# A change to a kernel

A Trainium2 kernel in raw Bass. Each change is traced through the code before it is run; then its result is given, and at the end why.

## The inputs

The reference program's inputs, by name, type and shape:

~~~text
L0_attn_a_x: float32 [8, 512, 128]
L0_attn_a_Wq: float32 [128, 128]
L0_attn_a_bq: float32 [128]
L0_attn_a_Wk: float32 [128, 128]
L0_attn_a_bk: float32 [128]
L0_attn_a_Wv: float32 [128, 128]
L0_attn_a_bv: float32 [128]
L0_attn_a_Wo: float32 [128, 128]
L0_attn_a_bo: float32 [128]
L0_attn_a_decay_param: float32 []
L0_attn_b_Wq: float32 [128, 128]
L0_attn_b_bq: float32 [128]
L0_attn_b_Wk: float32 [128, 128]
L0_attn_b_bk: float32 [128]
L0_attn_b_Wv: float32 [128, 128]
L0_attn_b_bv: float32 [128]
L0_attn_b_Wo: float32 [128, 128]
L0_attn_b_bo: float32 [128]
L0_attn_b_head_mask: float32 [16]
L0_ffn_centroids: float32 [8, 128]
L0_ffn_ln_g: float32 [8, 128]
L0_ffn_ln_b: float32 [8, 128]
L0_ffn_w1: float32 [8, 512, 128]
L0_ffn_b1: float32 [8, 512]
L0_ffn_w2: float32 [8, 128, 512]
L0_ffn_b2: float32 [8, 128]
~~~

## The kernel

This version passes the check below. Parts that the changes do not touch are left out, as marked.

~~~python
import concourse.bass as bass
from concourse import mybir
from contextlib import ExitStack
F32 = mybir.dt.float32
F32R = mybir.dt.float32r
I32 = mybir.dt.int32
ALU = mybir.AluOpType
ACT = mybir.ActivationFunctionType
AX = mybir.AxisListType
D = 128
B, S = 8, 512
C = S // 128
NT = B * C
E, F = 8, 512
FC = F // 128
TILES = NT + E - 1
H, HD = 16, 8
G = 4
SETS = H // G
# ... lines 20 to 24 left out
def wait(eng, sem, per, b):
    if isinstance(b, int) and b < 0:
        return
    eng.wait_ge(sem, per * (b + 1))
def at_least(eng, sem, value):
    if isinstance(value, int) and value <= 0:
        return
    eng.wait_ge(sem, value)
def apart(eng, sem, value, passed):
    if isinstance(value, int) and value <= 0:
        return
    eng.wait_ge(sem, value)
    eng.sem_inc(passed, 1)
class Round:
    def __init__(self, b, half, par):
        self.b, self.half, self.par = b, half, par
# ... lines 41 to 60 left out
def hybrid(nc, x_in, Wq_a, bq_a, Wk_a, bk_a, Wv_a, bv_a, Wo_a, bo_a, decay,
# ... lines 62 to 64 left out
    with ctx:
        def sb(name, shape, dt=F32, c=ctx):
            return c.enter_context(nc.sbuf_tensor(name, shape, dt))
        early = ExitStack()
        held = []
        def sem(name):
            if held is None:
                return ctx.enter_context(nc.semaphore(name))
            held.append(early.enter_context(nc.semaphore(name)))
            return held[-1]
        PS = ctx.enter_context(nc.psum_tensor("PS", [128, 8, 512], F32))
        bank = [PS[:, i, :] for i in range(8)]
        quad = [b_.rearrange("p (c d) -> p c d", c=C) for b_ in bank]
        sorted_x = nc.dram_tensor("sorted_x", [TILES * 128, D], F32, kind="Internal").ap()
        sorted_y = nc.dram_tensor("sorted_y", [TILES * 128, D], F32, kind="Internal").ap()
        dve_passed, pool_passed, sp_passed = (ctx.enter_context(nc.semaphore(n))
                                              for n in ("dve_passed", "pool_passed", "sp_passed"))
        X = sb("X", [128, NT, D])
        XH = sb("XH", [128, NT, D])
        AFF = sb("AFF", [128, NT, E])
# ... lines 85 to 92 stand in the diff
        ID = CON[:, 0:128]
        LOW = CON[:, 128:256]
# ... lines 95 to 102 left out
        ONES = sb("ONES", [128, 128])
# ... lines 104 to 107 left out
        WB = sb("WB", [128, 4, D])
        REP = sb("REP", [128, 4, D])
# ... lines 110 to 115 stand in the diff
            W1U = sb("W1U", [128, 2, F], c=c0)
            B1E = sb("B1E", [128, E, FC], c=c0)
            B1R = sb("B1R", [128, 2, FC, D], c=c0)
            B2R = sb("B2R", [128, E, D], c=c0)
            SM = sb("SMALL", [61, D], c=c0)
            HM = sb("HM", [1, H], c=c0)
            u_mask, u_maskv = sem("u_mask"), sem("u_maskv")
            WBN = sb("WBN", [128, 4, D], c=c0)
            DT = sb("DT", [128, 4], c=c0)
            u_con, u_small, u_w, u_rep, u_b2 = (sem("u_" + n) for n in ("con", "small", "w", "rep", "b2"))
            u_w1n = [sem(f"u_w1n{i}") for i in range(2)]
            u_w2n = [sem(f"u_w2n{i}") for i in range(2)]
            u_col, u_colv, u_wbt, u_wbv = sem("u_col"), sem("u_colv"), sem("u_wbt"), sem("u_wbv")
            u_w1t, u_w1u, u_w1g, u_w2t, u_w2v = (sem("u_" + n) for n in ("w1t", "w1u", "w1g", "w2t", "w2v"))
            u_b1, u_b1e, u_b1r, u_c2, u_c2v = (sem("u_" + n) for n in ("b1", "b1e", "b1r", "c2", "c2v"))
            u_dec, u_e, u_ones, u_zero, u_xz = (sem("u_" + n) for n in ("dec", "e", "ones", "zero", "xz"))
            ZERO = sb("ZERO", [128, D], c=c0)
            block = c0.enter_context(nc.Block())
            @block.sync
            def _(sp):
                sp.dma_start(CON[:, :], consts).then_inc(u_con, 16)
# ... lines 137 to 145 stand in the diff
                    wait(sp, u_w1t, 1, r.b - 2)
# ... lines 147 to 154 left out
                sp.dma_start(sorted_x.rearrange("(t p) d -> p t d", p=128),
                             ZERO[:, :][:, None, :].broadcast_to([128, TILES, D])).then_inc(u_xz, 16)
                sp.wait_ge(u_xz, 16)
            @block.scalar
            def _(act):
                for k, w in enumerate((Wq_a, Wk_a, Wv_a, Wo_a)):
                    act.dma_start(WA[:, k, :], w).then_inc(u_w, 16)
                for k, v in enumerate((bv_a, bo_a, bv_b, bo_b)):
                    act.dma_start(REP[:, k, :], v[None, :].broadcast_to([128, D])).then_inc(u_rep, 16)
                act.dma_start(B2R[:, :, :], b2[None, :, :].broadcast_to([128, E, D])).then_inc(u_b2, 16)
                act.dma_start(DT[:, 0:1], decay[None, :].broadcast_to([128, 1])).then_inc(u_rep, 16)
# ... lines 166 to 172 stand in the diff
                    act.wait_ge(u_w1t, r.b + 1)
                    wait(act, u_b1, 1, r.b - 2)
                    wait(act, u_w1g, 1, r.b - 2)
                    nc.scalar.copy(W1U[:, r.par, :], bank[r.par][:, :]).then_inc(u_w1u, 1)
                    act.wait_ge(u_w2t, r.b + 1)
                    nc.scalar.copy(W2T[:, ds(r.b, 1), :, :].rearrange("p e c d -> p (e c) d"),
                                   quad[2 + r.par]).then_inc(u_w2v, 1)
                rounds(act, 0, 2, 8, 7, take)
            @block.gpsimd
            def _(pool):
                nc.gpsimd.memset(ONES[:, :], 1.0).then_inc(u_ones, 1)
                pool.wait_ge(u_mask, 16)
                nc.gpsimd.tensor_copy(SM[0:1, :].rearrange("o (h d) -> o h d", h=H),
                                      HM[:, :, None].broadcast_to([1, H, HD])).then_inc(u_maskv, 1)
                nc.gpsimd.memset(ZERO[:, :], 0.0).then_inc(u_zero, 1)
            @block.vector
            def _(dve):
                dve.wait_ge(u_col, 1)
                nc.vector.tensor_copy(COL[:, :], bank[0][:, 0:61]).then_inc(u_colv, 1)
# ... lines 192 to 201 left out
                def fold(r):
# ... lines 203 to 213 left out
                    nc.vector.tensor_copy(B1R[:, r.par, :, :],
                                          b1e[:, :, None].broadcast_to([128, FC, D])).then_inc(u_b1r, 1)
# ... lines 216 to 224 left out
            def _(pe):
                pe.wait_ge(u_con, 16)
                pe.wait_ge(u_small, 128)
                pe.wait_ge(u_maskv, 1)
                nc.tensor.transpose(bank[0][:, 0:61], SM[:, :], ID[0:61, 0:61]).then_inc(u_col, 1)
# ... lines 230 to 234 left out
                pe.wait_ge(u_wbv, 2)
# ... lines 236 to 263 left out
        with ExitStack() as c1:
# ... lines 265 to 283 left out
            x_here = [sem(f"a_x_here{i}") for i in range(2)]
            (stats, aggr, veps, rstd, u_done, xbo, uT, uTv, q_mm, qv, qd, k_mm, ke, kr, kt, v_mm, vv,
             s_mm, sm, kT_mm, kp, U_mm, mem, r_mm, rtv, o_mm, x1, stats1, aggr1, chain1, rstd1, u1, base,
             u1T_mm, u1Tv, aff_mm, affv) = (sem("a_" + n) for n in (
                 "stats aggr veps rstd u xbo uT uTv q qv qd k ke kr kt v vv s sm kT kp U mem r rtv o x1 "
                 "stats1 aggr1 chain1 rstd1 u1 base u1T u1Tv aff affv").split())
            block = c1.enter_context(nc.Block())
            LO, HI, END = 3, 7, 9
            @block.sync
            def _(sp):
                def load(r):
                    wait(sp, x_here[r.par], 16, r.half - 1)
                    sp.dma_start(X[:, ds(C * r.b, C), :],
                                 x_in[ds(r.b, 1), :, :].rearrange("o (c p) d -> p (o c) d", p=128)
                                 ).then_inc(x_here[r.par], 16)
                rounds(sp, 0, 2, 8, 7, load)
            @block.vector
            def _(dve):
# ... lines 302 to 345 left out
                def step(t):
# ... lines 347 to 367 left out
                    if t.within(B):
# ... lines 369 to 374 left out
                        dve.wait_ge(v_mm, r.b + 1)
                        nc.vector.tensor_tensor(V[r.par][:, :, :], quad[3],
                                                BVA[:, None, :].broadcast_to([128, C, D]), ALU.add).then_inc(vv, 1)
# ... lines 378 to 390 left out
            def _(pool):
# ... lines 392 to 438 left out
            def _(act):
                def step(t):
                    if t.within(B):
                        r = t
                        act.wait_ge(uT, r.b + 1)
                        wait(act, v_mm, 1, r.b - 2)
                        nc.scalar.copy(UT[r.par][:, :], bank[0][:, :]).then_inc(uTv, 1)
                    if (t + -1).within(B):
# ... lines 447 to 449 left out
                        nc.scalar.mul(KP[r.par][:, :, :], quad[3], DEC[:, 128:129]).then_inc(kp, 1)
                    if t.within(B):
# ... lines 452 to 455 left out
                        nc.scalar.activation(QT[r.par][:, :], bank[1][:, :], ACT.Identity, bias=BQA).then_inc(qv, 1)
                        act.wait_ge(k_mm, r.b + 1)
                        wait(act, kt, 1, r.b - 2)
                        nc.scalar.activation(KE[r.par][:, :], bank[2][:, :], ACT.Exp, bias=BKA).then_inc(ke, 1)
                        nc.scalar.activation(KR[r.par][:, :], bank[2][:, :], ACT.Relu, bias=BKA).then_inc(kr, 1)
                    if (t + -1).within(B):
# ... lines 462 to 464 left out
                        nc.scalar.copy(RT[r.par][:, :], bank[5][:, :]).then_inc(rtv, 1)
                    if (t + -2).within(B):
# ... lines 467 to 469 left out
                        nc.scalar.copy(U1T[r.par][:, :], bank[0][:, :]).then_inc(u1Tv, 1)
                rounds(act, 0, LO, HI, END, step)
            @block.tensor
            def _(pe):
                def step(t):
# ... lines 475 to 519 left out
                    if f.within(B):
# ... lines 521 to 524 left out
                        i.then_inc(v_mm, 1)
# ... lines 526 to 553 left out
        if upto == 1:
            with ExitStack() as cd:
                dd = sem("dd")
                block = cd.enter_context(nc.Block())
                @block.sync
                def _(sp):
                    for k, t in enumerate((X[:, :, :], XH[:, :, :])):
                        sp.dma_start(dbg[k].rearrange("(t p) d -> p t d", p=128), t).then_inc(dd, 16)
                    sp.dma_start(dbg[2, :, 0:8].rearrange("(t p) d -> p t d", p=128), AFF[:, :, :]).then_inc(dd, 16)
                    sp.dma_start(dbg[2, 0:128, 8:72], W1T[:, 3, 0:64]).then_inc(dd, 16)
                    sp.dma_start(dbg[2, 128:256, 8:72], C2[:, 3, 0:64]).then_inc(dd, 16)
# ... lines 565 to 572 stand in the diff
                EQ = sb(f"EQ{tag}", [128, NT, E], c=c)
                KEY = sb(f"KEY{tag}", [128, NT, E], c=c)
# ... lines 575 to 588 left out
                amax, exd, onehot, counts, chain, pos = (sem(f"r{tag}_{n}") for n in
                                                         ("amax", "exd", "onehot", "counts", "chain", "pos"))
                idx_here, xs_here = sem(f"r{tag}_idx"), sem(f"r{tag}_xs")
                sent = [sem(f"r{tag}_sent{i}") for i in range(2)]
                block = c.enter_context(nc.Block())
                code = CODE[:, None, :].broadcast_to([128, NT, E])
                @block.vector
                def _(dve):
# ... lines 597 to 631 left out
                    link(nc.vector.tensor_tensor(CMP[:, :, :], ROW39[0:1, :, None].broadcast_to([1, TILES, E - 1]),
                                                 CUM[0:1, None, 0:E - 1].broadcast_to([1, TILES, E - 1]),
# ... lines 634 to 636 left out
                    dve.wait_ge(pos, 1)
                    def stage(r):
# ... lines 639 to 644 stand in the diff
                    nc.scalar.activation(EX[:, :], AM[:, :], ACT.Exp, scale=-1.0).then_inc(exd, 1)
                    def stage(r):
                        at_least(act, sent[r.par], 16 * C * r.half)
                        nc.scalar.copy(XS[r.par][:, :, :], XH[:, ds(C * r.b, C), :]).then_inc(xs_here, 1)
                    rounds(act, 0, 2, 8, 7, stage)
                @block.tensor
                def _(pe):
                    pe.wait_ge(onehot, 1)
                    oh = OH[:, :, :].rearrange("p e t -> p (e t)")
                    nc.tensor.matmul(bank[0][:, 0:E * NT], LOW, oh, start=True, stop=True)
                    nc.tensor.matmul(bank[1][:, 0:E * NT], ONES[:, :], oh, start=True, stop=True).then_inc(counts, 1)
                @block.gpsimd
                def _(pool):
                    def send(r):
                        pool.wait_ge(idx_here, r.b + 1)
                        apart(pool, xs_here, r.b + 1, pool_passed)
                        for c_ in range(C):
                            nc.gpsimd.indirect_dma_start(
                                sorted_x, bass.IndirectOffsetOnAxis(ap=IDX[r.par][:, c_:c_ + 1], axis=0),
                                XS[r.par][:, c_, :], None).then_inc(sent[r.par], 16)
                    rounds(pool, 0, 2, 8, 7, send)
# ... lines 666 to 672 stand in the diff
                XT = [sb(f"f{tag}_xt{i}", [128, 128], c=c) for i in range(NB)]
                HM = [sb(f"f{tag}_h{i}", [128, FC, 128], c=c) for i in range(NB)]
                Y = [sb(f"f{tag}_y{i}", [128, D], c=c) for i in range(NB)]
                x_in_ = [sem(f"f{tag}_xin{i}") for i in range(NB)]
                w_in = [sem(f"f{tag}_win{i}") for i in range(NB)]
                y_out = [sem(f"f{tag}_yout{i}") for i in range(NB)]
                xt_mm, xtv, h_mm, hv, y_mm, yv = (sem(f"f{tag}_" + n) for n in ("xt", "xtv", "h", "hv", "y", "yv"))
                XB, HB, YB = (0, 1, 0), (3, 4, 5), (2, 6, 7)
                block = c.enter_context(nc.Block())
# ... lines 682 to 696 left out
                def _(sp):
                    def load(t, use, k):
                        at_least(sp, xt_mm, t - 2)
                        sp.dma_start(XT_IN[k][:, :], sorted_x[ds(128 * t, 128), :]).then_inc(x_in_[k], 16)
                        e = expert(sp, t)
                        at_least(sp, h_mm, t - 2)
                        sp.dma_start(W1B[k][:, :], W1T[:, ds(e, 1), :].rearrange("p e f -> p (e f)")
                                     ).then_inc(w_in[k], 16)
                    tiles(sp, load, 0)
                @block.gpsimd
                def _(pool):
                    def store(t, use, k):
                        pool.wait_ge(yv, t + 1)
                        nc.gpsimd.dma_start(sorted_y[ds(128 * t, 128), :], Y[k][:, :]).then_inc(y_out[k], 16)
                    tiles(pool, store, 0)
                    for k in range(NB):
                        pool.wait_ge(y_out[k], 16 * TILES // NB)
                @block.scalar
                def _(act):
                    def step(t, use, k):
                        act.wait_ge(xt_mm, t + 1)
                        at_least(act, h_mm, t - 2)
                        nc.scalar.copy(XT[k][:, :], bank[XB[k]][:, 0:128]).then_inc(xtv, 1)
                    tiles(act, step, 0)
                @block.vector
                def _(dve):
                    def step(t, use, k):
                        z = back(t, use, k, 0)
                        if z:
                            e = expert(dve, z[0])
                            dve.wait_ge(h_mm, z[0] + 1)
                            at_least(dve, y_mm, z[0] - 2)
                            nc.vector.tensor_tensor(
                                HM[k][:, :, :], quad[HB[k]],
                                NB1[:, ds(e, 1), :].rearrange("p e c -> p (e c)")[:, :, None]
                                .broadcast_to([128, FC, 128]), ALU.max).then_inc(hv, 1)
                        z = back(t, use, k, 1)
                        if z:
                            e = expert(dve, z[0])
                            dve.wait_ge(y_mm, z[0] + 1)
                            at_least(dve, y_out[z[2]], 16 * z[1])
                            nc.vector.tensor_tensor(Y[z[2]][:, :], bank[YB[z[2]]][:, 0:D],
                                                    C2[:, ds(e, 1), :].rearrange("p e d -> p (e d)"),
                                                    ALU.add).then_inc(yv, 1)
                    tiles(dve, step, 1)
                @block.tensor
                def _(pe):
                    def step(t, use, k):
                        z = back(t, use, k, 0)
                        if z:
                            pe.wait_ge(x_in_[k], 16 * (use + 1))
                            at_least(pe, xtv, t - (0, 2, 1)[k])
                            nc.tensor.transpose(bank[XB[k]][:, 0:128], XT_IN[k][:, :], ID).then_inc(xt_mm, 1)
# ... lines 750 to 760 left out
                        if z:
# ... lines 762 to 765 left out
                            for f in range(FC):
                                m = nc.tensor.matmul(bank[YB[kk]][:, 0:D], HM[kk][:, f, :],
                                                     W2T[:, ds(e, 1), f, :].rearrange("p e d -> p (e d)"),
                                                     start=(f == 0), stop=(f == FC - 1))
                            m.then_inc(y_mm, 1)
                    tiles(pe, step, 2)
        def attention():
            with ExitStack() as c:
# ... lines 774 to 798 stand in the diff
                 u3T_mm, u3Tv, aff_mm, affv) = (sem("b_" + n) for n in (
                     "idx x2 xbo stats aggr veps rstd u2 u2T u2Tv q qf k kf q_parts k_parts "
                     "q_stack k_stack v vv mx_mm mx mh mhl ones_in s exps av o_v "
# ... lines 802 to 807 stand in the diff
                gath = [sem(f"b_gath{i}") for i in range(2)]
                O, MISC = bank[6], bank[7]
                MQ = quad[7]
                SLOTS = SETS * C
# ... lines 812 to 816 left out
                def misc_free(pe, t, k):
                    for back_ in range(1, 3 * SLOTS):
# ... lines 819 to 825 left out
                        at_least(pe, signal, per * r.b + s + 1)
                        return
                def m_slot(t, k):
                    return (t, 2 + k // C) if k < SLOTS // 2 else (t + 1, k // C - 2)
                FIRST, LO, HI, END = -2, 2, 6, 8
# ... lines 831 to 853 stand in the diff
                            r = t + ahead
                            if not r.within(B):
                                continue
                            if what == "q":
                                stack(r, QS, (QHI, QHI, QLO), q_parts, q_stack)
                            if what == "k":
                                stack(r, KS, (KHI, KLO, KHI), k_parts, k_stack)
# ... lines 861 to 876 stand in the diff
                                GA[r.par][:, c_, :], None, sorted_y,
                                bass.IndirectOffsetOnAxis(ap=IDX[r.par][:, c_:c_ + 1], axis=0)
                            ).then_inc(gath[r.par], 16)
                    def maxima(r, s):
                        pool.wait_ge(mx, SLOTS * G * r.b + C * G * (s + 1))
# ... lines 882 to 889 stand in the diff
                        wait(pool, u2, 1, r.b - 2)
# ... lines 891 to 894 left out
                    def rstd_out(r):
# ... lines 896 to 906 left out
                        op(tt[:, 6, :], tt[:, 5, :], EPS1, ALU.add)
# ... lines 908 to 914 stand in the diff
                        nc.gpsimd.tensor_tensor(lo[:, :], full[:, :], hi[:, :].bitcast(F32),
                                                ALU.subtract).then_inc(done, 1)
                    def step(t):
                        for k in range(SLOTS):
                            if k == 0 and (t + 2).within(B):
                                gather(t + 2)
                            if k == 2 and (t + -1).within(B):
                                r = t + -1
                                pool.wait_ge(otr_v, SETS * (r.b + 1))
                                wait(pool, att_mm, 1, r.b - 1)
                                nc.gpsimd.tensor_tensor(ATB[r.par][:, :, :], AT[r.par][:, :, :],
                                                        BVB[:, None, :].broadcast_to([128, C, D]),
                                                        ALU.add).then_inc(atb, 1)
# ... lines 928 to 941 left out
                            if k == 13 and (t + -1).within(B):
# ... lines 943 to 945 left out
                                nc.gpsimd.tensor_tensor(xb, xb, U3[r.par][:, :, :], ALU.add).then_inc(base, 1)
# ... lines 947 to 951 left out
                @block.vector
                def _(dve):
# ... lines 954 to 959 stand in the diff
                        dve.wait_ge(gath[r.par], 16 * C * (r.half + 1))
                        for c_ in range(C):
                            i = nc.vector.scalar_tensor_tensor(xs(r, c_), GA[r.par][:, c_, :],
                                                               ALPHA[:, ds(C * r.b + c_, 1)], xs(r, c_),
                                                               ALU.mult, ALU.add)
                        i.then_inc(x2, 1)
# ... lines 966 to 977 left out
                    def step(t):
                        for k in range(SLOTS):
# ... lines 980 to 982 left out
                            if r.within(B):
                                for g in range(G):
                                    n = SLOTS * G * r.b + C * G * s + G * (k % C) + g
                                    dve.wait_ge(mx_mm, n + 1)
# ... lines 987 to 990 left out
                            if what == "otr" and r.within(B):
                                n = SETS * r.b + s
                                rows = MQ.rearrange("p c (g a) -> p c g a", g=G)
                                dve.wait_ge(otr_mm, n + 1)
# ... lines 995 to 1001 stand in the diff
                                    ALU.mult).then_inc(otr_v, 1)
# ... lines 1003 to 1028 left out
                            if what == "aff" and r.within(B):
                                apart(dve, aff_mm, r.b + 1, dve_passed)
# ... lines 1031 to 1033 left out
                            if k == 4 and (t + 2).within(B):
                                add_ffn(t + 2)
# ... lines 1036 to 1042 stand in the diff
                                                                ALU.subtract, ALU.mult)
                                i.then_inc(u2, 1)
                    rounds(dve, FIRST, LO, HI, END, step)
                @block.scalar
                def _(act):
# ... lines 1048 to 1053 left out
                    def step(t):
                        for k in range(SLOTS):
                            if t.within(B):
                                r = t
                                for j in range(2):
                                    act.wait_ge(s_mm, 2 * SLOTS * r.b + 2 * k + j + 1)
                                    at_least(act, av, SLOTS * r.b + k - 1)
                                    nc.scalar.activation(P[k % 2][:, 2 * j:2 * j + 2, :], PS[:, 2 * j:2 * j + 2, :],
                                                         ACT.Exp, scale=SCALE).then_inc(exps, 1)
                            what, ahead, s = misc[k]
                            r = t + ahead
# ... lines 1065 to 1077 stand in the diff
                                    wait(act, q_parts, 1, r.b - 1)
                                    nc.scalar.activation(QF[:, :], MISC, ACT.Identity, bias=BQB).then_inc(qf, 1)
# ... lines 1080 to 1083 left out
                                if what == "v":
                                    act.wait_ge(v_mm, r.b + 1)
# ... lines 1086 to 1088 left out
                                if what == "att":
                                    act.wait_ge(att_mm, r.b + 1)
                                    wait(act, o_mm, 1, r.b - 1)
                                    nc.scalar.copy(ATT[r.par][:, :], MISC).then_inc(att_v, 1)
                                if what == "u3T":
                                    act.wait_ge(u3T_mm, r.b + 1)
                                    wait(act, aff_mm, 1, r.b - 1)
                                    nc.scalar.copy(U3T[r.par][:, :], MISC).then_inc(u3Tv, 1)
                            if k % C == 0:
                                r, s = (t, k // C - 1) if k else (t + -1, SETS - 1)
                                if r.within(B):
                                    n = SETS * r.b + s
                                    act.wait_ge(av, SLOTS * r.b + C * (s + 1))
                                    at_least(act, otr_mm, n - 1)
                                    nc.scalar.copy(OSB[s % 2][:, :], O).then_inc(o_v, 1)
# ... lines 1104 to 1110 stand in the diff
                        if c_ == 0:
                            at_least(pe, o_v, SETS * r.b + s)
                            if k == 0:
                                pe.wait_ge(vv, r.b + 1)
                        pe.wait_ge(exps, 2 * (SLOTS * r.b + k + 1))
# ... lines 1116 to 1119 left out
                    def step(t):
                        for k in range(SLOTS):
                            for j in range(2):
# ... lines 1123 to 1147 stand in the diff
                            if r.within(B):
                                misc_free(pe, t, k)
                                if what == "u2T":
# ... lines 1151 to 1153 left out
                                    i.then_inc(u2T_mm, 1)
# ... lines 1155 to 1160 left out
                                if what == "mt":
# ... lines 1162 to 1168 stand in the diff
                                    pe.wait_ge(u2Tv, r.b + 1)
                                    nc.tensor.matmul(MISC, WB[:, 0 if what == "q" else 1, :], U2T[r.par][:, :],
                                                     start=True, stop=True).then_inc(q_mm if what == "q" else k_mm, 1)
                                if what == "v":
# ... lines 1173 to 1175 left out
                                    i.then_inc(v_mm, 1)
                                if what == "att":
                                    pe.wait_ge(atb, r.b + 1)
# ... lines 1179 to 1203 left out
        def finish():
            with ExitStack() as c:
                IDX = [sb(f"z_IDX{i}", [128, C], I32, c=c) for i in range(2)]
                GA = [sb(f"z_GA{i}", [128, C, D], c=c) for i in range(2)]
                idx_here, done = sem("z_idx"), sem("z_done")
                gath = [sem(f"z_gath{i}") for i in range(2)]
                stored = sem("z_stored")
                block = c.enter_context(nc.Block())
                @block.gpsimd
                def _(pool):
                    def gather(r):
                        wait(pool, done, 1, r.b - 2)
                        apart(pool, idx_here, r.b + 1, pool_passed)
                        for c_ in range(C):
                            nc.gpsimd.indirect_dma_start(
                                GA[r.par][:, c_, :], None, sorted_y,
                                bass.IndirectOffsetOnAxis(ap=IDX[r.par][:, c_:c_ + 1], axis=0)
                            ).then_inc(gath[r.par], 16)
                    rounds(pool, 0, 2, 8, 7, gather)
                @block.vector
                def _(dve):
                    def index(r):
                        apart(dve, gath[r.par], 16 * C * r.half, dve_passed)
                        nc.vector.tensor_copy(IDX[r.par][:, :], POS[:, ds(C * r.b, C)]).then_inc(idx_here, 1)
                    def add(r):
                        if (r + 1).within(B):
                            index(r + 1)
                        dve.wait_ge(gath[r.par], 16 * C * (r.half + 1))
                        for c_ in range(C):
                            xs = X[:, ds(C * r.b + c_, 1), :].rearrange("p o d -> p (o d)")
                            i = nc.vector.scalar_tensor_tensor(xs, GA[r.par][:, c_, :],
                                                               ALPHA[:, ds(C * r.b + c_, 1)], xs,
                                                               ALU.mult, ALU.add)
                        i.then_inc(done, 1)
                    index(Round(0, 0, 0))
                    rounds(dve, 0, 1, 7, 7, add)
                @block.sync
                def _(sp):
                    def store(r):
                        sp.wait_ge(done, r.b + 1)
                        sp.dma_start(out[ds(r.b, 1), :, :].rearrange("o (c p) d -> p (o c) d", p=128),
                                     X[:, ds(C * r.b, C), :]).then_inc(stored, 16)
                    rounds(sp, 0, 2, 8, 7, store)
                    sp.wait_ge(stored, 16 * B)
        def dump(n, parts):
            with ExitStack() as cd:
                dd = sem("dd")
                cd.enter_context(nc.allow_non_contiguous_dma(reason="debug"))
                block = cd.enter_context(nc.Block())
                @block.sync
                def _(sp):
                    for o, i in parts:
                        sp.dma_start(o, i).then_inc(dd, 16)
                    sp.wait_ge(dd, 16 * len(parts))
        with nc.Block() as block:
            @block.gpsimd
            def _(pool):
                for s in held:
# ... lines 1262 to 1273 stand in the diff
        attention()
        if upto == 4:
# ... lines 1276 to 1283 stand in the diff
        'L0_attn_b_Wk', 'L0_attn_b_bk', 'L0_attn_b_Wv', 'L0_attn_b_bv', 'L0_attn_b_Wo', 'L0_attn_b_bo',
# ... lines 1285 to 1319 left out
~~~

## The check

Each version is built for the chip and then run in the instruction-level simulator with its race detector on. The run must end, and the outputs must be finite and agree with the reference within bounds. A version can fail by a data race, a semaphore race, a deadlock, NaN or inf, wrong values, a read of memory that it has not written, or a refusal by the build. The simulator fills memory that was never written with NaN and refuses most reads of bytes that still belong to an earlier tile.

## Change 1, to the kernel above

~~~diff
--- before.py
+++ after.py
@@ -85,8 +85,6 @@
         POS = sb("POS", [128, NT], I32)
         ALPHA = sb("ALPHA", [128, NT])
         TE = sb("TE", [1, TILES], I32)
-        W1T = sb("W1T", [128, E, F])
-        W2T = sb("W2T", [128, E, FC, D])
         NB1 = sb("NB1", [128, E, FC])
         C2 = sb("C2", [128, E, D])
         CON = sb("CON", [128, 1080])
@@ -110,6 +108,11 @@
         DEC = sb("DEC", [128, 129])
         DROW = sb("DROW", [128, 129])
         BVA, BOA, BVB, BOB = (REP[:, k, :] for k in range(4))
+        weights = ExitStack()
+        W1T = sb("W1T", [128, E, F], c=weights)
+        W2T = sb("W2T", [128, E, FC, D], c=weights)
+        w1_dram = nc.dram_tensor("w1_kept", [128, E * F], F32, kind="Internal").ap()
+        w2_dram = nc.dram_tensor("w2_kept", [128, E * F], F32, kind="Internal").ap()
         with ExitStack() as c0:
             W1N = sb("W1N", [128, 2, FC, D], c=c0)
             W2N = sb("W2N", [128, 2, F], c=c0)
@@ -137,9 +140,13 @@
                 sp.dma_start(HM[:, :], head_mask[None, :]).then_inc(u_mask, 16)
                 rows = [(ln_g, 1, 9), (ln_b, 9, 17), (b1.rearrange("e (c f) -> (e c) f", c=FC), 17, 49),
                         (cent, 49, 57), (bq_a[None, :], 57, 58), (bk_a[None, :], 58, 59),
-                        (bq_b[None, :], 59, 60), (bk_b[None, :], 60, 61)]
+                        ]
                 for src, a, z in rows:
                     sp.dma_start(SM[a:z, :], src).then_inc(u_small, 16)
+                with nc.allow_non_contiguous_dma(reason="256 numbers"):
+                    for src, a in ((bq_b, 59), (bk_b, 60)):
+                        sp.dma_start(SM[a:a + 1, :].rearrange("o (x s) -> o x s", s=SETS),
+                                     src[None, :].rearrange("o (s x) -> o x s", s=SETS)).then_inc(u_small, 16)
                 for k, w in enumerate((Wq_b, Wk_b, Wv_b, Wo_b)):
                     sp.dma_start(WBN[:, k, :], w).then_inc(u_w, 16)
                 def load(r):
@@ -166,7 +173,10 @@
                 act.wait_ge(u_rep, 80)
                 nc.scalar.activation(DT[:, 1:2], DT[:, 0:1], ACT.Exp, scale=-1.0).then_inc(u_e, 1)
                 act.wait_ge(u_wbt, 1)
-                nc.scalar.copy(WB[:, 0:3, :], quad[1][:, 0:3, :]).then_inc(u_wbv, 1)
+                for k in range(2):
+                    nc.scalar.copy(WB[:, k, :].rearrange("p (g d s) -> p g s d", g=G, s=SETS),
+                                   quad[1][:, k, :].rearrange("p (s g d) -> p g s d", g=G, s=SETS))
+                nc.scalar.copy(WB[:, 2, :], quad[1][:, 2, :]).then_inc(u_wbv, 1)
                 act.wait_ge(u_colv, 1)
                 nc.scalar.mul(WB[:, 3, :], quad[1][:, 3, :], MASKH).then_inc(u_wbv, 1)
                 def take(r):
@@ -565,8 +575,9 @@
                     sp.dma_start(dbg[2, 256:384, 8:40], NB1[:, :, :].rearrange("p e c -> p (e c)")).then_inc(dd, 16)
                     sp.wait_ge(dd, 96)
             return
-        def route(tag):
+        def route(tag, W1T, W2T):
             with ExitStack() as c:
+                w_kept = sem(f"r{tag}_w")
                 AM = sb(f"AM{tag}", [128, NT], c=c)
                 EX = sb(f"EX{tag}", [128, NT], c=c)
                 EX1 = sb(f"EX1{tag}", [128, NT], c=c)
@@ -639,6 +650,12 @@
                         apart(dve, sent[r.par], 16 * C * r.half, dve_passed)
                         nc.vector.tensor_copy(IDX[r.par][:, :], POS[:, ds(C * r.b, C)]).then_inc(idx_here, 1)
                     rounds(dve, 0, 2, 8, 7, stage)
+                @block.sync
+                def _(sp):
+                    for kept, w in ((w1_dram, W1T[:, :, :].rearrange("p e f -> p (e f)")),
+                                    (w2_dram, W2T[:, :, :, :].rearrange("p e c d -> p (e c d)"))):
+                        sp.dma_start(*((kept, w) if tag == 1 else (w, kept))).then_inc(w_kept, 16)
+                    sp.wait_ge(w_kept, 32)
                 @block.scalar
                 def _(act):
                     act.wait_ge(amax, 1)
@@ -666,7 +683,7 @@
                     for i in range(2):
                         pool.wait_ge(sent[i], 16 * C * B // 2)
         NB = 3
-        def experts(tag):
+        def experts(tag, W1T, W2T):
             with ExitStack() as c:
                 XT_IN = [sb(f"f{tag}_x{i}", [128, D], c=c) for i in range(NB)]
                 W1B = [sb(f"f{tag}_w{i}", [128, F], c=c) for i in range(NB)]
@@ -774,25 +791,27 @@
                 def two(name, shape, dt=F32):
                     return [sb(f"b_{name}{i}", shape, dt, c=c) for i in range(2)]
                 IDX = two("IDX", [128, C], I32)
-                GA = two("GA", [128, C, D])
+                GA = [sb("b_GA", [128, C, D], c=c)] * 2
                 st, mv, st3, mv3 = two("st", [128, C, 6]), two("mv", [128, C, 2]), two("st3", [128, C, 6]), \
                     two("mv3", [128, C, 2])
                 tmp = two("tmp", [128, 8, C])
-                U2, U2T = two("U2", [128, C, D]), two("U2T", [128, S])
+                U2, U2T = [sb("b_U2", [128, C, D], c=c)] * 2, [sb("b_U2T", [128, S], c=c)] * 2
                 QF, KF = sb("b_QF", [128, S], c=c), sb("b_KF", [128, S], c=c)
                 QHI, QLO = sb("b_QHI", [128, S], F32R, c=c), sb("b_QLO", [128, S], F32R, c=c)
                 KHI, KLO = sb("b_KHI", [128, S], F32R, c=c), sb("b_KLO", [128, S], F32R, c=c)
-                QS, KS = two("QS", [128, SETS, S], F32R), two("KS", [128, SETS, S], F32R)
+                QS, KS = two("QS", [128, SETS, S], F32R), two("KS", [128, SETS, G, S], F32R)
+                ZERO = sb("b_ZERO", [G, S], c=c)
                 VA = two("VA", [128, C, H, AUG])
                 NM = two("NM", [128, SETS, C, G])
                 MH = two("MH", [128, SETS, C, G], F32R)
-                MHL = two("MHL", [128, SETS, C, G, 2])
+                MHL = two("MHL", [128, SETS, C, 2, G])
                 MTS = [sb(f"b_MTS{i}", [2 * G, S], F32R, c=c) for i in range(2)]
                 P = two("P", [128, G, S])
                 OSB = two("OSB", [128, S])
                 RC = two("RC", [128, C, G])
-                AT, ATB, ATT = two("AT", [128, C, D]), two("ATB", [128, C, D]), two("ATT", [128, S])
-                U3, U3T = two("U3", [128, C, D]), two("U3T", [128, S])
+                AT, ATB = [sb("b_AT", [128, C, D], c=c)] * 2, [sb("b_ATB", [128, C, D], c=c)] * 2
+                ATT, U3 = [sb("b_ATT", [128, S], c=c)] * 2, [sb("b_U3", [128, C, D], c=c)] * 2
+                U3T = [sb("b_U3T", [128, S], c=c)] * 2
                 (idx_here, x2, xbo, stats, aggr, veps, rstd, u2, u2T_mm, u2Tv, q_mm, qf, k_mm, kf, q_parts, k_parts,
                  q_stack, k_stack, v_mm, vv, mx_mm, mx, mh, mhl, ones_in, s_mm, exps, av, o_v,
                  otr_mm, rc, otr_v, atb, att_mm, att_v, o_mm, x3, stats3, aggr3, chain3, rstd3, u3, base,
@@ -802,6 +821,7 @@
                      "otr rc otr_v atb att att_v o x3 stats3 aggr3 chain3 rstd3 u3 base "
                      "u3T u3Tv aff affv").split())
                 mt_mm = sem("b_mt_mm")
+                k_zero, q_clear = sem("b_k_zero"), sem("b_q_clear")
                 q_hi, k_hi, vones, va_zero = sem("b_q_hi"), sem("b_k_hi"), sem("b_vones"), sem("b_va_zero")
                 mt_v = sem("b_mt_v")
                 mrow = [sem(f"b_mrow{s}") for s in range(SETS)]
@@ -831,23 +851,28 @@
                 block = c.enter_context(nc.Block())
                 @block.sync
                 def _(sp):
+                    sp.wait_ge(k_zero, 1)
                     for p in range(2):
                         for g in range(G):
-                            sp.dma_start(KS[p][32 * g + 24:32 * g + 26, :, :].bitcast(F32)
-                                         .rearrange("r s (c k) -> r (s c) k", c=C),
-                                         ONES[0:2, None, :].broadcast_to([2, SETS * C, 128])
-                                         ).then_inc(ones_in, 16)
+                            for s in range(SETS):
+                                sp.dma_start(KS[p][32 * g + 24:32 * g + 26, s, g, :].bitcast(F32)
+                                             .rearrange("r (c k) -> r c k", c=C),
+                                             ONES[0:2, None, :].broadcast_to([2, C, 128])).then_inc(ones_in, 16)
                     def stack(r, dst, parts, src_ready, done):
                         apart(sp, src_ready, r.b + 1, sp_passed)
-                        apart(sp, done, 16 * 3 * G * SETS * r.b, sp_passed)
+                        apart(sp, done, 16 * 3 * G * r.b, sp_passed)
                         apart(sp, s_mm, 2 * SLOTS * (r.b - 1), sp_passed)
                         for n, part in enumerate(parts):
                             for g in range(G):
+                                z = slice(32 * g + 8 * n, 32 * g + 8 * n + 8)
+                                to = dst[r.par][z, :, :] if dst is QS else dst[r.par][z, :, g, :]
+                                sp.dma_start(to.bitcast(F32), part[32 * g:32 * g + 32, :].bitcast(F32)
+                                             ).then_inc(done, 16)
+                        if dst is QS:
+                            for m in range(2):
                                 for s in range(SETS):
-                                    a = 32 * s + 8 * g
-                                    z = 32 * g + 8 * n
-                                    sp.dma_start(dst[r.par][z:z + 8, s, :].bitcast(F32),
-                                                 part[a:a + 8, :].bitcast(F32)).then_inc(done, 16)
+                                    sp.dma_start(QS[r.par][24 + m:128:32, s, :].bitcast(F32), ZERO[:, :]
+                                                 ).then_inc(q_clear, 16)
                     def step(t):
                         for k in range(SLOTS):
                             what, ahead, s = misc[k]
@@ -861,16 +886,17 @@
                             if what == "mt":
                                 n = SETS * r.b + s
                                 apart(sp, mt_v, n + 1, sp_passed)
-                                apart(sp, mrow[s], 16 * G * r.b, sp_passed)
-                                for g in range(G):
-                                    sp.dma_start(QS[r.par][32 * g + 24:32 * g + 26, s, :].bitcast(F32),
-                                                 MTS[s % 2][2 * g:2 * g + 2, :].bitcast(F32)
+                                apart(sp, mrow[s], 32 * r.b, sp_passed)
+                                at_least(sp, mx_mm, SLOTS * G * r.b + C * G * (s + 1))
+                                for m in range(2):
+                                    sp.dma_start(QS[r.par][24 + m:128:32, s, :].bitcast(F32),
+                                                 MTS[s % 2][G * m:G * m + G, :].bitcast(F32)
                                                  ).then_inc(mrow[s], 16)
                     rounds(sp, FIRST, LO, HI, END, step)
                 @block.gpsimd
                 def _(pool):
                     def gather(r):
-                        wait(pool, x2, 1, r.b - 2)
+                        wait(pool, x2, 1, r.b - 1)
                         apart(pool, idx_here, r.b + 1, pool_passed)
                         for c_ in range(C):
                             nc.gpsimd.indirect_dma_start(
@@ -882,8 +908,8 @@
                         apart(pool, mt_mm, SETS * (r.b - 2) + s + 1, pool_passed)
                         nc.gpsimd.tensor_copy(MH[r.par][:, s, :, :], NM[r.par][:, s, :, :]).then_inc(mh, 1)
                         apart(pool, mh, SETS * r.b + s + 1, pool_passed)
-                        nc.gpsimd.tensor_copy(MHL[r.par][:, s, :, :, 0], MH[r.par][:, s, :, :].bitcast(F32))
-                        nc.gpsimd.tensor_tensor(MHL[r.par][:, s, :, :, 1], NM[r.par][:, s, :, :],
+                        nc.gpsimd.tensor_copy(MHL[r.par][:, s, :, 0, :], MH[r.par][:, s, :, :].bitcast(F32))
+                        nc.gpsimd.tensor_tensor(MHL[r.par][:, s, :, 1, :], NM[r.par][:, s, :, :],
                                                 MH[r.par][:, s, :, :].bitcast(F32), ALU.subtract).then_inc(mhl, 1)
                     def rstd_in(r):
                         pool.wait_ge(aggr, r.b + 1)
@@ -908,7 +934,7 @@
                         op(tt[:, 3, :], tt[:, 6, :], MHALF, ALU.pow)
                         nc.gpsimd.tensor_tensor(tt[:, 7, :], tt[:, 3, :], tt[:, 2, :], ALU.mult).then_inc(rstd3, 1)
                     def parts(r, full, hi, lo, ready, stacked, first, done):
-                        wait(pool, stacked, 16 * 3 * G * SETS, r.b - 1)
+                        wait(pool, stacked, 16 * 3 * G, r.b - 1)
                         apart(pool, ready, r.b + 1, pool_passed)
                         nc.gpsimd.tensor_copy(hi[:, :], full[:, :]).then_inc(first, 1)
                         pool.wait_ge(first, r.b + 1)
@@ -954,6 +980,10 @@
                     for p in range(2):
                         i = nc.vector.memset(VA[p][:, :, :, :], 0.0)
                     i.then_inc(va_zero, 1)
+                    for p in range(2):
+                        nc.vector.memset(KS[p][:, :, :, :].bitcast(F32), 0.0)
+                        nc.vector.memset(QS[p][:, :, :].bitcast(F32), 0.0)
+                    nc.vector.memset(ZERO[:, :], 0.0).then_inc(k_zero, 1)
                     def xs(r, c_):
                         return X[:, ds(C * r.b + c_, 1), :].rearrange("p o d -> p (o d)")
                     def add_ffn(r):
@@ -995,7 +1025,7 @@
                                 nc.vector.reciprocal(RC[s % 2][:, :, :], rows[:, :, :, HD]).then_inc(rc, 1)
                                 dve.wait_ge(rc, n + 1)
                                 if s == 0:
-                                    wait(dve, atb, 1, r.b - 2)
+                                    wait(dve, atb, 1, r.b - 1)
                                 nc.vector.tensor_tensor(
                                     AT[r.par][:, :, 32 * s:32 * s + 32].rearrange("p c (g d) -> p c g d", g=G),
                                     rows[:, :, :, 0:HD], RC[s % 2][:, :, :, None].broadcast_to([128, C, G, HD]),
@@ -1036,7 +1066,7 @@
                             if k == 8 and (t + 2).within(B):
                                 r = t + 2
                                 dve.wait_ge(rstd, r.b + 1)
-                                wait(dve, u2T_mm, 1, r.b - 2)
+                                wait(dve, u2T_mm, 1, r.b - 1)
                                 for c_ in range(C):
                                     i = nc.vector.tensor_scalar(U2[r.par][:, c_, :], xs(r, c_),
                                                                 mv[r.par][:, c_, 0:1], tmp[r.par][:, 0, c_:c_ + 1],
@@ -1065,13 +1095,13 @@
                             if r.within(B):
                                 if what == "u2T":
                                     act.wait_ge(u2T_mm, r.b + 1)
-                                    wait(act, v_mm, 1, r.b - 2)
+                                    wait(act, v_mm, 1, r.b - 1)
                                     nc.scalar.copy(U2T[r.par][:, :], MISC).then_inc(u2Tv, 1)
                                 if what == "mt":
                                     n = SETS * r.b + s
                                     act.wait_ge(mt_mm, n + 1)
                                     sb_, rb = (s - 2, r.b) if s >= 2 else (s + 2, r.b - 1)
-                                    at_least(act, mrow[sb_], 16 * G * (rb + 1))
+                                    at_least(act, mrow[sb_], 32 * (rb + 1))
                                     nc.scalar.copy(MTS[s % 2][:, :], MISC[0:2 * G, :]).then_inc(mt_v, 1)
                                 if what == "q":
                                     act.wait_ge(q_mm, r.b + 1)
@@ -1104,7 +1134,7 @@
                     rounds(act, FIRST, LO, HI, END, step)
                 @block.tensor
                 def _(pe):
-                    pe.wait_ge(ones_in, 16 * 2 * G)
+                    pe.wait_ge(ones_in, 16 * 2 * G * SETS)
                     pe.wait_ge(vones, 1)
                     def products(r, k):
                         s, c_ = k // C, k % C
@@ -1123,25 +1153,24 @@
                                 if t.within(B):
                                     r, s, c_ = t, k // C, k % C
                                     if c_ == 0 and j == 0:
-                                        pe.wait_ge(mrow[s], 16 * G * (r.b + 1))
+                                        pe.wait_ge(mrow[s], 32 * (r.b + 1))
                                     at_least(pe, exps, 2 * (SLOTS * r.b + k) + j - 1)
                                     for g in (2 * j, 2 * j + 1):
-                                        i = nc.tensor.matmul(bank[g], KS[r.par][32 * g:32 * g + 26, s,
-                                                                                128 * c_:128 * c_ + 128],
-                                                             QS[r.par][32 * g:32 * g + 26, s, :],
-                                                             start=True, stop=True)
+                                        i = nc.tensor.matmul(bank[g], KS[r.par][:, s, g, 128 * c_:128 * c_ + 128],
+                                                             QS[r.par][:, s, :], start=True, stop=True)
                                     i.then_inc(s_mm, 1)
                                 r, s = m_slot(t, k)
                                 if r.within(B):
                                     if k == SLOTS // 2 and j == 0:
-                                        pe.wait_ge(q_stack, 16 * 3 * G * SETS * (r.b + 1))
-                                        pe.wait_ge(k_stack, 16 * 3 * G * SETS * (r.b + 1))
+                                        pe.wait_ge(q_stack, 16 * 3 * G * (r.b + 1))
+                                        pe.wait_ge(k_stack, 16 * 3 * G * (r.b + 1))
+                                        pe.wait_ge(q_clear, 16 * 2 * SETS * (r.b + 1))
                                     for g in (2 * j, 2 * j + 1):
                                         n = SLOTS * G * r.b + C * G * s + G * (k % C) + g
                                         at_least(pe, mx, n - 1)
                                         qt = 128 * (k % C)
-                                        nc.tensor.matmul(bank[4 + g % 2], QS[r.par][32 * g:32 * g + 24, s, qt:qt + 128],
-                                                         KS[r.par][32 * g:32 * g + 24, s, :],
+                                        nc.tensor.matmul(bank[4 + g % 2], QS[r.par][:, s, qt:qt + 128],
+                                                         KS[r.par][:, s, g, :],
                                                          start=True, stop=True).then_inc(mx_mm, 1)
                             what, ahead, s = misc[k]
                             r = t + ahead
@@ -1162,7 +1191,7 @@
                                     pe.wait_ge(mhl, SETS * r.b + s + 1)
                                     for c_ in range(C):
                                         i = nc.tensor.transpose(MQ[0:2 * G, c_, :],
-                                                                MHL[r.par][:, s, c_, :, :].rearrange("p g r -> p (g r)"),
+                                                                MHL[r.par][:, s, c_, :, :].rearrange("p m g -> p (m g)"),
                                                                 ID)
                                     i.then_inc(mt_mm, 1)
                                 if what in ("q", "k"):
@@ -1262,12 +1291,13 @@
                     pool.sem_clear(s)
         held = None
         early.close()
-        route(1)
+        route(1, W1T, W2T)
         if upto == 2:
             return dump(2, [(dbg[0], sorted_x[0:4096, :]), (dbg[1, :, 0:1].rearrange("(t p) o -> p (t o)", p=128), ALPHA[:, :]),
                             (dbg[1, 0:1, 64:103], TE[:, :].bitcast(F32)),
                             (dbg[2, :, 0:1].rearrange("(t p) o -> p (t o)", p=128), POS[:, :].bitcast(F32))])
-        experts(1)
+        experts(1, W1T, W2T)
+        weights.close()
         if upto == 3:
             return dump(3, [(dbg[0], sorted_y[0:4096, :]), (dbg[1, 0:896], sorted_y[4096:, :]),
                             (dbg[2, :, 0:1].rearrange("(t p) o -> p (t o)", p=128), POS[:, :].bitcast(F32))])
@@ -1276,8 +1306,10 @@
             return dump(4, [(dbg[k].rearrange("(t p) d -> p t d", p=128), t) for k, t in
                             enumerate((X[:, :, :], XH[:, :, :]))] +
                         [(dbg[2, :, 0:8].rearrange("(t p) d -> p t d", p=128), AFF[:, :, :])])
-        route(2)
-        experts(2)
+        W1T = sb("W1T2", [128, E, F])
+        W2T = sb("W2T2", [128, E, FC, D])
+        route(2, W1T, W2T)
+        experts(2, W1T, W2T)
         finish()
 _INS = ['L0_attn_a_x', 'L0_attn_a_Wq', 'L0_attn_a_bq', 'L0_attn_a_Wk', 'L0_attn_a_bk', 'L0_attn_a_Wv',
         'L0_attn_a_bv', 'L0_attn_a_Wo', 'L0_attn_a_bo', 'L0_attn_a_decay_param', 'L0_attn_b_Wq', 'L0_attn_b_bq',
~~~

### Trace

1. Hunks in order.
- W1T and W2T (16 KiB a partition each) move to the stack `weights`; DRAM `w1_kept` and `w2_kept` are added.
- Six plain SM loads remain, plus two permuted rows (59, 60) on `u_small`.
- WB columns 0 and 1 are copied in (g d s) order.
- `route` gets `w_kept` and SP copies; `experts` takes the weights as arguments.
- Attention: GA, U2, U2T, AT, ATB, ATT, U3, U3T become single; KS gains a G axis; ZERO is new; MHL is reordered; `k_zero` and `q_clear` are new.
- SP: the ones, stack, clear and mt DMAs change. Pool, DVE and ACT waits change.
- PE: operands become 128 rows, with new counts.
- Tail: `weights.close()`, then W1T2 and W2T2.

2. Weights. `weights` is entered after the printed persistent buffers and before c0; c0, c1, route 1 and experts 1 are closed before `weights.close()`, so it is on top when released. Route 1 runs `dma_start(kept, w)` twice, 32 in all, and `sp.wait_ge(w_kept, 32)` holds SP until both have landed. Route 2 loads W1T2 and W2T2 with (w, kept) and waits for 32 on its own semaphore before experts 2 reads them. Each side is [128, 4096]. Both functions use their parameters, so the later rebinding reaches them.

3. Small rows. 6 + 2 = 8 DMAs give 128, matching `pe.wait_ge(u_small, 128)`. Destination index x*4+s takes source s*32+x with x = 8g+d, so bias row 32g+4d+s holds feature 32s+8g+d.

4. WB. Output "p (g d s) -> p g s d" against input "p (s g d) -> p g s d" puts the same feature in column 32g+4d+s. Both are [128,4,4,8], fp32, PSUM to SBUF, legal for ScalarE. ACT is strict FIFO, and the increment rides on the third copy, so `u_wbv` still reaches 2. The folding of ln_b into the bias is partly left out; the printed PE wait `u_wbv, 2` precedes it.

5. Stack. `to` for Q is [8,4,512], from part rows 32g..32g+31: 16384 elements each side, in the order d, s, column. Source row 4d+s goes to partition 32g+8n+d, set s. K uses `[z, :, g, :]` the same way. Is the unequal shape refused? The counts and order agree, the destination steps partitions only in dim 0, and the run of 512 is contiguous. The Trainium skill's DMA page ("DMA: Bandwidth & Descriptors") warns only about later dims that step partitions. Whether the builder insists on equal shapes is not shown; this stays a risk.

6. Zeros. DVE clears both KS, both QS and then ZERO, incrementing `k_zero` on the last; SP waits on it before any DMA. Ones go to rows 32g+24 and 32g+25 of [s, g]: 2·4·4 = 32 DMAs, 512, equal to `16 * 2 * G * SETS`. For head g every KS row outside its group stays zero and rows 26 to 31 are zero, so the 128-row contraction equals the old 26-row one. All QS rows are initialised, so zero never meets NaN.

7. Maxima must see rows 24 and 25 of QS as zero. Per round, `q_clear` gets 2·4 DMAs = 128; PE waits 128(r+1) at k = 8: 128 for r = 0, 640 for r = 4, 1024 for r = 7. Can round r+1 clears fill round r's count? SP issuing mt(r,0) before stack(r+1) would exclude it. The full `misc` table is left out, but stack(r+1) is needed by PE at k = 8 of step r, and `s_mm` of round r-1 must be complete first. PE meets `q_clear` of round r at k = 8 of step r-1, with score slots k = 9 to 15 of round r-1 after it. `apart(sp, s_mm, 2 * SLOTS * (r.b - 1))` for stack(r+1) is 32r, that is, after all those scores. For r >= 1 PE has therefore passed its wait. Closed without the table for r >= 1.

8. mrow. Does the mt row overwrite zeros while maxima read? SP now waits `mx_mm` at 64r + 16(s+1), exactly all four chunks and heads of set s. Maxima on Pool already require `mx` of that count, so the wait adds no cycle. Two DMAs give 32; ACT, SP and PE all use 32 per round. The clear of round r overwrites rows of r-2, whose last scores are complete by `s_mm`, and those scores followed `mrow`.

9. MHL and MTS. (m g) gives MTS row 4m+g; `24 + m:128:32` is partitions 24+m, 56+m, 88+m, 120+m, four rows for g = 0..3. The transpose source is 8 contiguous columns, legal. The Pool inputs and outputs are [128,4,4].

10. Stack counts: 3·G = 12 DMAs, 192 per round; SP `done`, Pool `stacked` and PE all use 16·3·G.

11. Single buffers.
- GA: gather(r) waits for x2 ≥ r; add_ffn(r-1) was at k = 4 one step earlier.
- U2: DVE waits for u2T_mm ≥ r at k = 8 of step r-2; stack(r-1) was needed by PE at k = 8 of that step, so u2T(r-1) precedes it in PE's order.
- U2T: ACT waits for v_mm ≥ r. Could PE wait on ACT before v(r-1)? That hangs on the left-out slot order.
- AT: `atb` ≥ r at s = 0; Pool's atb(r-1), at k = 2 of step r, needs only otr of r-1 and att_mm of r-2.
- ATB, ATT and U3T are already guarded by `att_mm`, `o_mm` and `aff_mm` at r-1.
- U3's writer and its waits are left out.

12. Space. KS +49152, ZERO +2048, singles -16384, weights -32768: net +2048 bytes. Printed persistent buffers sum to about 50.7 KB. Attention gives 156576 bytes if AUG is 32, total about 207256 against about 208 KiB. Left-out buffers prevent a full total; growth of 2 KiB leaves no visible overflow.

13. Operands. KS `[:, s, g, 128 columns]` is 128×128 stationary and QS 128×512 moving, one bank of output; for maxima the roles swap. Banks 0–3 and 4–5 are as before, and with one full row tile there is no clash between row tiles.

14. Weighing: no printed line yields a fault. The riskiest new access is the overwriting of the QS zero rows by the maxima rows, closed by `at_least(sp, mx_mm, SLOTS * G * r.b + C * G * (s + 1))`. What remains is U3's unseen wait, the slot of v against u2T, space, and the shape of the stack DMA. A pass is the forecast.

Verdict before the run: it passes the check (chance of passing: 75 in 100).

### Result

The version passed the check.

## Why change 1 passed

A near version failed with a semaphore race:

~~~text
SemaphoreRace: PE (I-7355) waits for semaphore $222 b_ones_in >= 128, which can be met by SP (I-3428) (incremented it to 16), SP (I-3429) (incremented it to 32), SP (I-3430) (incremented it to 48), SP (I-3431) (incremented it to 64), SP (I-3432) (incremented it to 80), SP (I-3433) (incremented it to 96), SP (I-3434) (incremented it to 112), SP (I-3435) (incremented it to 128) and also by SP (I-3431) (incremented it to 64), SP (I-3432) (incremented it to 80), SP (I-3433) (incremented it to 96), SP (I-3434) (incremented it to 112), SP (I-3435) (incremented it to 128), SP (I-3436) (incremented it to 144), SP (I-3437) (incremented it to 160), SP (I-3438) (incremented it to 176): on hardware the  [cut]
~~~

From that version to this one:

~~~diff
--- before.py
+++ after.py
@@ -1135,5 +1135,5 @@
                 @block.tensor
                 def _(pe):
-                    pe.wait_ge(ones_in, 16 * 2 * G)
+                    pe.wait_ge(ones_in, 16 * 2 * G * SETS)
                     pe.wait_ge(vones, 1)
                     def products(r, k):
~~~

The easiest place to break is the setup of the ones rows of `KS`. SP now runs two parities, four `g` and four `s`: 2·4·4 = 32 DMAs, each adding 16 to `ones_in`, 512 in all, with no wait between them. PE's `pe.wait_ge(ones_in, 16 * 2 * G * SETS)` asks for 512, a value that only all 32 complete DMAs can give.

The near version still waited for `16 * 2 * G` = 128, the total of the old eight DMAs. The message says so: 128 can be met by I-3428 to I-3435, and also by a set that runs from I-3431 to I-3438. The rule comes from the message and the skill's DMA page: completion is not FIFO per issuing engine, and DMAs in flight that share a semaphore can fill each other's counts, so a partial total names no particular transfer. Every printed PE wait for the ones is this one; `k_stack` counts other DMAs. PE could then have passed this wait before all the ones had landed. That effect on a chip was not run.

Ahead of the DMAs, `sp.wait_ge(k_zero, 1)` keeps the memsets from wiping the ones.

The trace in hindsight. The forecast was right. Step 6 decided it: it recounts 32 DMAs and 512 and matches them to the PE wait, the very line the near version lacked, though it does not say why a smaller count would race. Step 5 is false in "warns only about later dims that step partitions": the DMA page also warns of patterns that run past the tensor's row and of destinations named twice. The pass settles the builder's acceptance of the unequal stack shapes, and the space doubt. Step 12 rested on a guessed AUG of 32, and its "Printed persistent buffers sum to about 50.7 KB" is false: the printed ones sum to 48388 bytes, and 50.7 KB is reached only with WA and COL, whose declarations are left out. In step 11, U2T and U3 rested on left-out lines.

To carry over. When a change splits setup DMAs into more transfers on one semaphore with no wait between them, recount the total and check that every consumer waits for all of it, since a partial count does not tell which transfers have landed.
